# A change to a kernel

A Trainium2 kernel in raw Bass. Each change is traced through the code before it is run; then its result is given, and at the end why.

## The inputs

The reference program's inputs, by name, type and shape:

~~~text
x: float32 [512, 512]
src: int32 [16896]
dst: int32 [16896]
edge_type_2: int32 [16896]
L0_gnn_Wq: float32 [512, 512]
L0_gnn_bq: float32 [512]
L0_gnn_Wk: float32 [512, 512]
L0_gnn_bk: float32 [512]
L0_gnn_Wv: float32 [512, 512]
L0_gnn_bv: float32 [512]
L0_gnn_Wo: float32 [512, 512]
L0_gnn_bo: float32 [512]
L0_gnn_W1: float32 [512, 1024]
L0_gnn_b1: float32 [1024]
L0_gnn_W2: float32 [1024, 512]
L0_gnn_b2: float32 [512]
L0_gnn_g1: float32 [512]
L0_gnn_be1: float32 [512]
L0_gnn_g2: float32 [512]
L0_gnn_be2: float32 [512]
L1_gnn_lin_W: float32 [512, 512]
L1_gnn_lin_b: float32 [512]
L1_gnn_lin_a: float32 [512]
L1_gnn_conv_W1: float32 [2, 512, 512]
L1_gnn_conv_b1: float32 [2, 512]
L1_gnn_conv_a: float32 [2]
L1_gnn_conv_W2: float32 [2, 512, 512]
L1_gnn_conv_b2: float32 [2, 512]
L1_gnn_bn_gamma: float32 [2, 512]
L1_gnn_bn_beta: float32 [2, 512]
L2_gnn_W: float32 [512, 512]
L2_gnn_b: float32 [512]
L3_gnn_basis1: float32 [30, 512, 512]
L3_gnn_att1: float32 [2, 30]
L3_gnn_gate_w1: float32 [2, 512, 1]
L3_gnn_root1: float32 [512, 512]
L3_gnn_bias1: float32 [512]
L3_gnn_basis2: float32 [30, 512, 512]
L3_gnn_att2: float32 [2, 30]
L3_gnn_gate_w2: float32 [2, 512, 1]
L3_gnn_root2: float32 [512, 512]
L3_gnn_bias2: float32 [512]
~~~

## The kernel

This version passes the check below. Parts that the changes do not touch are left out, as marked.

~~~python
from contextlib import ExitStack
import concourse.bass as bass
import numpy as np
from concourse import mybir
F32 = mybir.dt.float32
F32R = mybir.dt.float32r
BF16 = mybir.dt.bfloat16
F16 = mybir.dt.float16
I32 = mybir.dt.int32
ALU = mybir.AluOpType
ACT = mybir.ActivationFunctionType
P = 128
N = 512
D = 512
C = D // P
HEADS = 8
HD = D // HEADS
# ... lines 18 to 33 left out
RELS = 2
KB = C * BASES
Q = RELS * C
COLT = 4
UNITS = P // COLT
BATCH = 4
BATCHES = UNITS // BATCH
# ... lines 41 to 53 stand in the diff
    COLS[_name] = sum(n for _, n in COLS.values()), _n
NCOLS = sum(n for _, n in COLS.values())
def build(nc, x, src, dst, etype, weights, rows, cols, alphas, att, basis, scratch, out):
    with ExitStack() as ctx:
        def sb(name, shape, dt=F32):
            return ctx.enter_context(nc.sbuf_tensor(name, shape, dt))
        names = {}
        def sem(name):
            if name not in names:
                names[name] = ctx.enter_context(nc.semaphore(name))
            return names[name]
        bank = [ctx.enter_context(nc.psum_tensor(f"bank{i}", [P, N], F32)) for i in range(8)]
        def places(first, then):
            with ExitStack() as early:
                a = [early.enter_context(nc.sbuf_tensor(*t)) for t in first]
            return a + [ctx.enter_context(nc.sbuf_tensor(*t)) for t in then]
# ... lines 70 to 77 stand in the diff
            [("vr", [P, C, D], F32), ("adjT", [P, C, N], F32)],
            [("G0_hi", [P, C, D], F32R), ("G0_lo", [P, C, D], F32R)])
        s01, gated0_hi, gated0_lo = places(
            [("s01", [P, 2 * C, D], F32)],
            [("gated0_hi", [P, C, D], F32R), ("gated0_lo", [P, C, D], F32R)])
        s0, s1 = s01[:, 0:C, :], s01[:, C:2 * C, :]
        bring, w_hi, w_lo = places(
            [("bring", [P, BATCH, COLT, D], F32)],
            [("w_hi", [P, 2 * C, D], F32R), ("w_lo", [P, 2 * C, D], F32R)])
# ... lines 87 to 94 stand in the diff
             ("unused", [P, 2 * C * D - C * N // 2 - C * N // 2 - 11 * ECH], F32)],
            [("gated1_hi", [P, C, D], F32R), ("gated1_lo", [P, C, D], F32R)])
        x_hi, x_lo = gated1_hi, gated1_lo
# ... lines 98 to 119 left out
            at = COLS[name][0]
            return colsb[:, at + i:at + i + n]
# ... lines 122 to 135 stand in the diff
            return 2 * C + 2 * c + use - 1 if use in (2, 3) else use * C + c + 1
        def blk(t, c):
            return slice(c * t, (c + 1) * t)
        with nc.Block() as block:
            @block.sync
            def _(sp):
# ... lines 142 to 168 left out
                for c in range(C):
                    sp.wait_ge(sem("rel1_out_sum"), c + 1)
                    sp.dma_start(out[:, c, :], hr[:, c, :]).then_inc(sem("out_stored"), 16)
                sp.wait_ge(sem("out_stored"), 16 * C)
            @block.gpsimd
            def _(pool):
                pool.memset(attw[:, :, :], 0.0).then_inc(sem("att_zero"), 1)
                pool.iota(iota[:, :], [[1, N]], base=0, channel_multiplier=0,
                          allow_small_or_imprecise_dtypes=True).then_inc(sem("iota"), 1)
                pool.memset(zeros[:, :], 0.0).then_inc(sem("zeros"), 1)
                pool.memset(ones[:, :], 1.0).then_inc(sem("ones"), 1)
                pool.memset(ident[:, :], 0.0).then_inc(sem("ident0"), 1)
# ... lines 181 to 196 stand in the diff
                    pool.dma_start(row(name), rows[i, :].partition_broadcast(P)).then_inc(
                        sem(f"row_slot{i % RSLOTS}_loaded"), 16)
                def load_w(layer):
                    for par in range(2):
                        pool.wait_ge(sem(f"w_stored{par}"), (layer + 1) * (BATCHES // 2) * COLT * 16)
# ... lines 202 to 223 stand in the diff
            @block.scalar
            def _(act):
# ... lines 226 to 228 left out
                def relu_norm(use, c, done):
                    root(use, c)
                    act.wait_ge(sem(f"nbias{use}"), c + 1)
                    act.activation(hr[:, c, :], xr[:, c, :], ACT.Relu, scale=st(use, c, 9),
                                   bias=st(use, c, 10)).then_inc(sem(done), 1)
# ... lines 234 to 243 stand in the diff
                        b = u // BATCH
                        act.wait_ge(sem("basis_used"), u + 1)
                        if b >= 2 and u % BATCH == 0:
                            act.wait_ge(sem(f"w_stored{b % 2}"), (b // 2) * COLT * 16)
                        act.copy(stage[:, b % 2, u % BATCH, :], bank[6 + u % 2][:, :]).then_inc(
                            sem("stage_ready"), 1)
                def qk_take(t):
                    which, c = divmod(t, C)
                    if which == 0:
                        act.wait_ge(sem("bq8"), 1)
                        act.wait_ge(sem("q_psum"), c + 1)
                        act.activation(qT[:, c, :], bank[c][:, :], ACT.Identity, scale=HD ** -0.5,
                                       bias=bq8[:, c:c + 1]).then_inc(sem("q"), 1)
                    else:
                        take("k", kT[:, c, :], c, col("bk", c))
                def distances(i):
# ... lines 260 to 262 left out
                    act.activation(distance[:, i % 2, :], iota[:, 0:P], ACT.Abs, scale=-1.0,
                                   bias=dst_lo[:, n:n + 1]).then_inc(sem("distance"), 1)
# ... lines 265 to 297 left out
                for it in range(2 * C):
                    for half in range(2):
                        act.wait_ge(sem("centred"), 2 * it + half + 1)
# ... lines 301 to 306 stand in the diff
                    act.copy(s0[:, c, :], bank[c][:, :]).then_inc(sem("ao"), 1)
                root(1, 0)
                root(1, 1)
                turn("adjT", adjT, 0)
                turn("adjT", adjT, 1)
                root(1, 2)
                turn("adjT", adjT, 2)
# ... lines 314 to 331 stand in the diff
                                   bias=st(4 + l, c, 11)).then_inc(sem(f"bn{l}"), 1)
                def x3_hi(c):
                    act.wait_ge(sem("x3_psum"), c + 1)
# ... lines 335 to 344 stand in the diff
                    root(4 + l, 1)
                    batch_norm(l, 0)
                    take(f"c2_{l}", s1[:, 2, :], 2, col("c2b", l * C + 2))
                    root(4 + l, 2)
                    batch_norm(l, 1)
                    take(f"c2_{l}", s1[:, 3, :], 3, col("c2b", l * C + 3))
                    if l == 0:
                        batch_norm(0, 2)
                        root(4, 3)
                        x3_hi(0)
# ... lines 355 to 366 stand in the diff
                        root(5, 3)
# ... lines 368 to 373 left out
                for c in range(C):
# ... lines 375 to 377 left out
                    act.activation(hr[:, c, :], xr[:, c, :], ACT.Relu, scale=gcn_s[:, c, 3:4],
                                   bias=gcn_s[:, c, 4:5]).then_inc(sem("h_gcn"), 1)
                    act.wait_ge(sem("h_gcn"), c + 1)
                    act.copy(x_hi[:, c, :], hr[:, c, :]).then_inc(sem("h_gcn_hi"), 1)
# ... lines 382 to 388 stand in the diff
                    act.activation(gate[:, layer, c, :], bank[4 + c % 2][:, 0:RELS], ACT.Sigmoid).then_inc(
                        sem("sigmoid"), 1)
                def gated(layer, c):
                    act.wait_ge(sem("sigmoid"), layer * C + c + 1)
                    for rel, g in enumerate((gated0_hi, gated1_hi)):
                        act.activation(g[:, c, :], hr[:, c, :], ACT.Copy,
                                       scale=gate[:, layer, c, rel:rel + 1]).then_inc(sem("gated_hi"), 1)
                def G_hi(layer, rel):
                    for c in range(C):
                        act.wait_ge(sem(f"G{rel}_psum"), layer * C + c + 1)
                        act.copy((G0_hi, G1_hi)[rel][:, c, :], bank[rel * C + c][:, :]).then_inc(sem("G_hi"), 1)
                def split_w(layer, rel):
                    if layer:
                        act.wait_ge(sem("rel_psum"), C)
                    else:
# ... lines 404 to 409 stand in the diff
                                   bias=st(7, c, 10)).then_inc(sem("h_rel0"), 1)
# ... lines 411 to 413 left out
                turn("relT0", hT, 0)
# ... lines 415 to 448 left out
            def _(dve):
                steps = [0]
                def step(ins):
                    steps[0] += 1
                    ins.then_inc(sem("dve_step"), 1)
                    return steps[0]
                def after(n):
                    dve.wait_ge(sem("dve_step"), n)
# ... lines 457 to 496 left out
                    dve.wait_ge(sem("v_psum"), c + 1)
# ... lines 498 to 557 left out
                NH = N // 2
# ... lines 559 to 561 left out
                def take_scores(it, half):
                    half_n, m = divmod(it, C)
                    if it >= 2 and half == 0:
                        dve.wait_ge(sem("pv_used"), it - 1)
                    if it < C:
                        dve.wait_ge(sem("mask"), m + 1)
                    for q in range(2 * half, 2 * half + 2):
                        h0 = 4 * (q // 2) + q % 2
                        dve.wait_ge(sem("scores_psum"), it * 4 + q + 1)
                        dve.tensor_tensor(scores_of(it)[:, h0:h0 + 3:2, :],
# ... lines 572 to 577 stand in the diff
                for it in range(2 * C):
                    sc = scores_of(it)
                    dve.wait_ge(sem("scores"), 4 * it + 4)
                    if it:
                        dve.wait_ge(sem("probs"), it)
# ... lines 583 to 601 left out
                def affine_norm(use, t, c, g, be, dest, done):
                    dve.wait_ge(sem("var_inverse"), norms(use, c))
# ... lines 604 to 609 stand in the diff
                dve.wait_ge(sem("ident"), 1)
                for c in range(C):
                    after(step(dve.tensor_tensor(qT[:, c, :], cnt[:, 0, c, :], cnt[:, 1, c, :], ALU.add)))
                    dve.tensor_tensor(qT[:, c, blk(P, c)], qT[:, c, blk(P, c)], ident[:, :],
                                      ALU.add).then_inc(sem("adj"), 1)
# ... lines 615 to 621 left out
                for c in range(C):
                    dve.wait_ge(sem("o_psum"), c + 1)
                    dve.wait_ge(sem("h_plus_bo"), c + 1)
                    after(step(dve.tensor_tensor(vr[:, c, :], bank[c][:, :], hr[:, c, :], ALU.add)))
# ... lines 626 to 631 stand in the diff
                for c in range(C):
                    dve.wait_ge(sem("h0"), c + 1)
                    dve.tensor_tensor(xr[:, c, :], xr[:, c, :], row("be2"), ALU.add).then_inc(sem("x_plus"), 1)
                dve.wait_ge(sem("adjT"), C)
                for c in range(C):
                    dve.tensor_copy(adjT_r[:, c, :], adjT[:, c, :]).then_inc(sem("adjT_r"), 1)
                def split(x, c, done):
# ... lines 639 to 645 stand in the diff
                    norm_stats(2, hr[:, c, :], c)
                    dve.wait_ge(sem("x_plus"), c + 1)
                    affine_norm(2, hr[:, c, :], c, "g2", xr[:, c, :], xr[:, c, :], "x1")
                    dve.wait_ge(sem("x1"), c + 1)
                    norm_stats(3, xr[:, c, :], c)
# ... lines 651 to 657 stand in the diff
                                                        ALU.min, ALU.mult)))
# ... lines 659 to 664 stand in the diff
                                                 ALU.mult)))
                    after(step(dve.tensor_scalar(st(4 + l, c, 11), st(4 + l, c, 6), st(4 + l, c, 10), -1.0,
                                                 ALU.mult, ALU.mult)))
                    dve.tensor_scalar(st(4 + l, c, 11), st(4 + l, c, 11), col("bet", l * C + c), None,
                                      ALU.add).then_inc(sem(f"bnb{l}"), 1)
                def x3_lo(c):
                    dve.wait_ge(sem("x3_hi"), c + 1)
                    dve.tensor_tensor(x_lo[:, :, blk(P, c)], bank[4 + c % 2][:, :].rearrange("p (f n) -> p f n", f=C),
                                      x_hi[:, :, blk(P, c)].bitcast(F32), ALU.subtract).then_inc(sem("x3"), 1)
                for l in range(2):
                    for c in range(C):
# ... lines 676 to 683 stand in the diff
                            norm_stats(4 + l, s1[:, c, :], c)
                        if l == 0 and c == C:
                            x3_lo(0)
# ... lines 687 to 694 stand in the diff
                        dve.tensor_tensor(xr[:, c, :], xr[:, c, :], bank[4 + c % 2][:, :], ALU.add).then_inc(
# ... lines 696 to 698 left out
                    if 1 <= c <= C:
                        dve.wait_ge(sem("dinv"), 1)
                        dve.wait_ge(sem("rstd"), norms(6, c - 1))
                        scale, bias = gcn_s[:, c - 1, 3:4], gcn_s[:, c - 1, 4:5]
                        after(step(dve.tensor_scalar(scale, st(6, c - 1, 9), gcn_s[:, c - 1, 2:3], None, ALU.mult)))
                        dve.tensor_scalar(bias, st(6, c - 1, 6), scale, -1.0, ALU.mult, ALU.mult).then_inc(
                            sem("gcn_nb"), 1)
                    if c >= 2:
                        dve.wait_ge(sem("h_gcn_hi"), c - 1)
# ... lines 708 to 713 stand in the diff
                                                        ALU.mult, ALU.add)))
                    after(step(dve.scalar_tensor_tensor(s1[:, c, :], s0[:, c, :], 0.01, s0[:, c, :], ALU.mult,
                                                        ALU.max)))
                    dve.wait_ge(sem("h_gcn"), c + 1)
                    dve.tensor_tensor(xr[:, c, :], xr[:, c, :], s1[:, c, :], ALU.add).then_inc(sem("x6"), 1)
# ... lines 719 to 725 left out
                def gated_lo(layer, c):
                    for rel, (hi, lo) in enumerate(((gated0_hi, gated0_lo), (gated1_hi, gated1_lo))):
                        dve.wait_ge(sem("gated_hi"), (layer * C + c) * RELS + rel + 1)
                        dve.scalar_tensor_tensor(lo[:, c, :], hr[:, c, :], gate[:, layer, c, rel:rel + 1],
                                                 hi[:, c, :].bitcast(F32), ALU.mult, ALU.subtract).then_inc(
                                                     sem(f"gated{rel}"), 1)
                def G_lo(layer, rel):
                    hi, lo = ((G0_hi, G0_lo), (G1_hi, G1_lo))[rel]
                    for c in range(C):
                        dve.wait_ge(sem("G_hi"), (layer * RELS + rel) * C + c + 1)
                        dve.tensor_tensor(lo[:, c, :], bank[rel * C + c][:, :], hi[:, c, :].bitcast(F32),
                                          ALU.subtract).then_inc(sem(f"G{rel}"), 1)
                def split_w(layer, rel):
                    dve.wait_ge(sem("w_hi"), layer * RELS + rel + 1)
                    dve.tensor_tensor(w_lo[:, blk(C, rel), :], qkw[:, blk(C, rel), :],
                                      w_hi[:, blk(C, rel), :].bitcast(F32), ALU.subtract).then_inc(
# ... lines 742 to 748 stand in the diff
                G_lo(0, 0)
                split_w(0, 1)
                for c in range(C):
                    dve.wait_ge(sem("h_rel0"), c + 1)
                    dve.tensor_tensor(xr[:, c, :], xr[:, c, :], row("bias2"), ALU.add).then_inc(
# ... lines 754 to 759 left out
                    after(step(dve.tensor_tensor(hr[:, c, :], bank[c][:, :], row("bias1"), ALU.add)))
# ... lines 761 to 776 left out
            def _(pe):
                def turn(src, c, ready, done, free=None):
                    pe.wait_ge(sem(ready), c + 1)
                    if c >= 2:
                        pe.wait_ge(sem(done), c - 1)
                    elif free:
                        pe.wait_ge(sem(free), C)
                    for f in range(C):
                        mm = pe.transpose(bank[4 + c % 2][:, blk(P, f)], src[:, c, blk(P, f)], ident[:, :])
                    mm.then_inc(sem(done + "_psum"), 1)
                unit = iter(range(2 * UNITS))
                def units(n):
                    for u in (next(unit) for _ in range(n)):
# ... lines 790 to 796 left out
                        for j in range(COLT):
                            mm = pe.matmul(bank[6 + u % 2][32 * j:32 * j + 32, :], attw[0:KB, u // UNITS, :],
# ... lines 799 to 801 left out
                IN_PAIRS = [(c, k) for k in range(C) for c in (0, 1)] + [(c, k) for c in (2, 3) for k in range(C)]
                BY_TILE = [(c, k) for c in range(C) for k in range(C)]
                ALL_BANKS = [(c, k) for k in range(C) for c in range(C)]
                def products(lhs, rhs, ready, done, order=IN_PAIRS, kn=C, cs=range(C), t0=0):
                    seen = 0
                    for c, k in order:
                        if c not in cs:
                            continue
                        need = max(k, c) + 1
                        if ready and need > seen:
                            pe.wait_ge(sem(ready), need + t0)
                            seen = need
# ... lines 814 to 827 stand in the diff
                        for c, k in order:
                            if c not in cs:
                                continue
                            need = (k if order is ALL_BANKS else max(k, c)) + 1
                            if ready and need > seen:
                                seen = need
                                pe.wait_ge(sem(ready), seen)
                            for i, x in enumerate((x_hi, x_lo)):
                                mm = pe.matmul(bank[c][:, :], x[:, k, blk(P, c)].bitcast(dt), counts[:, k, :],
# ... lines 837 to 901 left out
                NH = N // 2
# ... lines 903 to 918 left out
                for it in range(2 * C):
# ... lines 920 to 926 left out
                    pe.wait_ge(sem("probs"), it + 1)
                    for h in range(HEADS):
                        at = HD * (h % 2)
                        mm = pe.matmul(bank[h // 2][at:at + HD, blk(NH, half_n)], vr[:, m, blk(HD, h)],
                                       sc[:, h, :], start=(m == 0), stop=(m == C - 1), skip_group_check=True)
                    mm.then_inc(sem("pv_used"), 1)
                stage_row("o", s0, "ao", "o_psum")
                for c in range(C):
                    turn(qT, c, "adj", "adjT")
                units(2)
# ... lines 937 to 962 stand in the diff
                turn(hr, 2, "h2", "hT2")
                lin_tile(2)
                turn(hr, 3, "h2", "hT2")
# ... lines 966 to 973 stand in the diff
                turn(s1, 0, "bn0", "x3", "hT2")
                turn(s1, 1, "bn0", "x3", "hT2")
                units(2)
                aggregate_column(0)
                turn(s1, 2, "bn0", "x3")
                aggregate_column(1)
                turn(s1, 3, "bn0", "x3")
# ... lines 981 to 988 stand in the diff
                for c in range(C):
                    if c >= 2:
                        pe.wait_ge(sem("x5"), c - 1)
                    for f in range(C):
                        mm = pe.transpose(bank[4 + c % 2][:, blk(P, f)], s1[:, f, blk(P, c)], ident[:, :])
                    mm.then_inc(sem("x4_psum"), 1)
                    if c == 1:
                        units(2)
# ... lines 997 to 1003 stand in the diff
                        mm = pe.matmul(bank[4 + c % 2][:, 0:RELS], hT[:, k, blk(P, c)],
                                       col(f"gw{layer + 1}", k * RELS, RELS), start=(k == 0), stop=(k == C - 1))
                    mm.then_inc(sem("gates_psum"), 1)
                def G(layer, rel, ks):
                    parts = ((gated0_hi, gated0_lo), (gated1_hi, gated1_lo))[rel]
                    def rounds(dt, counts):
                        for k in ks:
                            pe.wait_ge(sem(f"gated{rel}"), layer * C + k + 1)
                            for f in range(C):
                                if k == 0 and layer and not rel:
# ... lines 1014 to 1028 stand in the diff
                    for k in range(C):
                        pe.matmul(bank[c][:, :], hT[:, k, blk(P, c)], w[:, k, :], start=(k == 0), stop=False)
# ... lines 1031 to 1033 left out
                    for rel, (g_hi, g_lo) in enumerate(((G0_hi, G0_lo), (G1_hi, G1_lo))):
                        for k in range(C):
                            for a, b in ((g_hi, w_hi), (g_hi, w_lo), (g_lo, w_hi)):
                                mm = pe.matmul(bank[c][:, :], a[:, k, blk(P, c)], b[:, rel * C + k, :],
# ... lines 1038 to 1082 left out
    weights = np.stack([_chunked(w) for w in (
        i["L0_gnn_Wq"], i["L0_gnn_Wk"], i["L0_gnn_Wv"], i["L0_gnn_Wo"], w1[:, :D], w1[:, D:], w2[:D], w2[D:],
        i["L1_gnn_lin_W"].T, conv1[0].T, conv2[0].T, conv1[1].T, conv2[1].T,
        i["L2_gnn_W"], i["L3_gnn_root1"], i["L3_gnn_root2"])])
# ... lines 1087 to 1110 left out
~~~

## The check

Each version is built for the chip and then run in the instruction-level simulator with its race detector on. The run must end, and the outputs must be finite and agree with the reference within bounds. A version can fail by a data race, a semaphore race, a deadlock, NaN or inf, wrong values, a read of memory that it has not written, or a refusal by the build. The simulator fills memory that was never written with NaN and refuses most reads of bytes that still belong to an earlier tile.

## Change 1, to the kernel above

~~~diff
--- before.py
+++ after.py
@@ -41,13 +41,20 @@
 EARLY_UNITS = 8
 WEIGHTS = ("q", "k", "v", "o", "f1a", "f1b", "f2a", "f2b", "lin",
            "c1_0", "c2_0", "c1_1", "c2_1", "gcn", "root1", "root2")
-WSLOTS = 4
-LAST_READ = {"q": ("q_psum", C), "k": ("k_psum", C), "v": ("v_psum", C), "o": ("o_psum", C),
-             "f1a": ("ff1_psum", C), "f1b": ("ff1_psum", 2 * C), "f2a": ("ff2_psum", C),
-             "f2b": ("ff2_psum", C), "lin": ("lin_psum", C), "c1_0": ("c1_0_psum", C),
-             "c2_0": ("c2_0_psum", C), "c1_1": ("c1_1_psum", C)}
+PLACE = {"q": 0, "k": 1, "v": 2, "o": 3, "f1a": "hT", "f1b": "hT", "f2a": "hT", "f2b": 0, "lin": 1,
+         "c1_0": "hT", "c2_0": "hT", "c1_1": "hT", "c2_1": "hT", "gcn": "hT", "root1": 2, "root2": 3}
+PARTS = {"f1a": (0, "k_psum", C), "f1b": (1, "o_psum", C), "lin": (1, "ff1_psum", 2 * C),
+         "c1_0": (0, "ff2_psum", C), "c2_0": (1, "lin_psum", C), "c1_1": (0, "c1_0_psum", C),
+         "c2_1": (1, "c2_0_psum", C), "gcn": (0, "c1_1_psum", C)}
+IN_PARTS = tuple(PARTS)
+LAST_READ = {"f1a": ("v_psum", C), "f1b": ("weight_parts", C), "f2a": ("weight_parts", 2 * C),
+             "f2b": ("ff1_psum", C), "lin": ("ff1_psum", C), "c1_0": ("ff2_psum", C),
+             "c2_0": ("weight_parts", 4 * C), "c1_1": ("weight_parts", 5 * C),
+             "c2_1": ("weight_parts", 6 * C), "gcn": ("weight_parts", 7 * C),
+             "root1": ("c2_1_psum", C), "root2": ("c2_1_psum", C)}
+T_ORDER = ("h1T", "hT2", "agg0", "agg1", "agg2")
 ROWS = ("bv", "bo", "g1", "be1", "b2", "g2", "be2", "lin_b", "lin_a", "gcn_b", "bias1", "bias2")
-RSLOTS = 6
+RSLOTS = 5
 COLS = {}
 for _name, _n in (("bq", C), ("bk", C), ("b1", 2 * C), ("c1b", 2 * C), ("c2b", 2 * C), ("gam", 2 * C),
                   ("bet", 2 * C), ("gw1", RELS * C), ("gw2", RELS * C)):
@@ -70,8 +77,9 @@
         xr = sb("xr", [P, C, D])
         hr = sb("hr", [P, C, D])
         hT = sb("hT", [P, C, D])
-        qkw, _, adjT_r = places(
-            [("qkw", [P, 2 * C, D], F32)], [("adj_part", [P, C, N], F32), ("adjT_r", [P, C, N], F32R)])
+        qkw, hT_hi, hT_lo = places(
+            [("qkw", [P, 2 * C, D], F32)], [("hT_hi", [P, C, D], F32R), ("hT_lo", [P, C, D], F32R)])
+        adjT_r = sb("adjT_r", [P, C, N], F32R)
         qT, kT = qkw[:, 0:C, :], qkw[:, C:2 * C, :]
         cnt = sb("cnt", [P, 2, C, N])
         vr, adjT, G0_hi, G0_lo = places(
@@ -87,8 +95,11 @@
         stage, G1_hi, G1_lo = places(
             [("stage", [P, 2, BATCH, D], F32)],
             [("G1_hi", [P, C, D], F32R), ("G1_lo", [P, C, D], F32R)])
-        wring01, cnt_r = places([("wring01", [P, 2, C, D], F32)], [("cnt_r", [P, 2, C, N], F32R)])
-        wring23 = sb("wring23", [P, 2, C, D])
+        wring01, w0_hi, w0_lo = places(
+            [("wring01", [P, 2, C, D], F32)], [("w0_hi", [P, C, D], F32R), ("w0_lo", [P, C, D], F32R)])
+        wring23, w1_hi, w1_lo = places(
+            [("wring23", [P, 2, C, D], F32)], [("w1_hi", [P, C, D], F32R), ("w1_lo", [P, C, D], F32R)])
+        cnt_r = (w0_hi, w0_lo)
         softmax_tmp, mask, edge_i, dst_part, edge_f, edge_w, _, gated1_hi, gated1_lo = places(
             [("softmax_tmp", [P, C, N // 2], F32), ("mask", [P, C, N], BF16), ("edge_i", [P, 3, ECH], I32),
              ("dst_part", [P, 2, ECH], I32), ("edge_f", [P, 5, ECH], F32), ("edge_w", [P, ECH], I32),
@@ -122,14 +133,16 @@
         def row(name):
             return rring[:, ROWS.index(name) % RSLOTS, :]
         def weight(name):
-            slot = WEIGHTS.index(name) % WSLOTS
-            return (wring01 if slot < 2 else wring23)[:, slot % 2, :, :]
+            slot = PLACE[name]
+            return hT[:, :, :] if slot == "hT" else (wring01, wring23)[slot // 2][:, slot % 2, :, :]
+        def weight_parts(name):
+            return ((w0_hi, w0_lo), (w1_hi, w1_lo))[PARTS[name][0]]
         def need_row(eng, name):
             i = ROWS.index(name)
             eng.wait_ge(sem(f"row_slot{i % RSLOTS}_loaded"), 16 * (i // RSLOTS + 1))
         def need_weight(eng, name):
-            i = WEIGHTS.index(name)
-            eng.wait_ge(sem(f"weight_slot{i % WSLOTS}_loaded"), 16 * (i // WSLOTS + 1))
+            place = [w for w in WEIGHTS if PLACE[w] == PLACE[name]]
+            eng.wait_ge(sem(f"weight_{PLACE[name]}_loaded"), 16 * (place.index(name) + 1))
         def st(use, c, a, b=None):
             return stat[:, use, c, a:(a + 1 if b is None else b)]
         def norms(use, c):
@@ -181,16 +194,16 @@
                 pool.wait_ge(sem("ident0"), 1)
                 pool.affine_select(out=ident[:, :], in_=ident[:, :], compare_op=ALU.not_equal, fill=1.0,
                                    base=0, pattern=[[-1, P]], channel_multiplier=1).then_inc(sem("ident"), 1)
-                for i in range(WSLOTS):
-                    pool.dma_start(weight(WEIGHTS[i]), weights[i]).then_inc(sem(f"weight_slot{i}_loaded"), 16)
+                for i in range(4):
+                    pool.dma_start(weight(WEIGHTS[i]), weights[i]).then_inc(sem(f"weight_{i}_loaded"), 16)
                 for i in range(RSLOTS):
                     pool.dma_start(row(ROWS[i]), rows[i, :].partition_broadcast(P)).then_inc(
                         sem(f"row_slot{i}_loaded"), 16)
                 def load_weight(name):
                     i = WEIGHTS.index(name)
-                    last, tiles = LAST_READ[WEIGHTS[i - WSLOTS]]
+                    last, tiles = LAST_READ[name]
                     pool.wait_ge(sem(last), tiles)
-                    pool.dma_start(weight(name), weights[i]).then_inc(sem(f"weight_slot{i % WSLOTS}_loaded"), 16)
+                    pool.dma_start(weight(name), weights[i]).then_inc(sem(f"weight_{PLACE[name]}_loaded"), 16)
                 def load_row(name, last):
                     i = ROWS.index(name)
                     pool.wait_ge(sem(last), C)
@@ -202,22 +215,21 @@
                     if layer:
                         pool.wait_ge(sem("w_lo"), RELS)
                     else:
-                        pool.wait_ge(sem("agg2_psum"), C)
+                        pool.wait_ge(sem("gcn_psum"), C)
                     pool.dma_start(qkw[:, :, :], scratch[layer]).then_inc(sem("w_loaded"), 16)
-                for n in ("f1a", "f1b", "f2a"):
+                load_row("g2", "v")
+                load_weight("f1a")
+                load_row("be2", "h_plus_bo")
+                load_weight("f1b")
+                load_row("lin_b", "h1")
+                load_row("lin_a", "h1")
+                load_weight("f2a")
+                load_row("gcn_b", "h1_plus_b2")
+                for n in ("f2b", "lin", "c1_0"):
                     load_weight(n)
-                load_row("be2", "v")
-                load_row("lin_b", "h_plus_bo")
-                load_weight("f2b")
-                load_row("lin_a", "h1")
-                load_row("gcn_b", "h1")
-                load_row("bias1", "h1_plus_b2")
-                load_weight("lin")
-                load_weight("c1_0")
-                load_weight("c2_0")
-                load_weight("c1_1")
-                load_row("bias2", "x1")
-                for n in ("c2_1", "gcn", "root1", "root2"):
+                load_row("bias1", "x1")
+                load_row("bias2", "x_plus")
+                for n in ("c2_0", "c1_1", "c2_1", "gcn", "root1", "root2"):
                     load_weight(n)
                 load_w(0)
                 load_w(1)
@@ -234,10 +246,20 @@
                 def turn(done, dest, c):
                     act.wait_ge(sem(done + "_psum"), c + 1)
                     act.copy(dest[:, :, blk(P, c)],
-                             bank[4 + c % 2][:, :].rearrange("p (f n) -> p f n", f=C)).then_inc(sem(done), 1)
+                             bank[4 + c % 2][:, :].rearrange("p (f n) -> p f n", f=C)).then_inc(
+                                 sem("T_hi" if done in T_ORDER else done), 1)
+                def split_weight(name):
+                    need_weight(act, name)
+                    act.wait_ge(sem(PARTS[name][1]), PARTS[name][2])
+                    if name == "c1_0":
+                        act.wait_ge(sem("weight_parts"), 3 * C)
+                    for k in range(C):
+                        act.copy(weight_parts(name)[0][:, k, :], weight(name)[:, k, :]).then_inc(
+                            sem("weight_hi"), 1)
                 def take(done, dest, c, bias=0.0, func=ACT.Identity, b=None):
                     act.wait_ge(sem(done + "_psum"), c + 1)
-                    act.activation(dest, bank[c % C][:, :], func, bias=bias).then_inc(sem(b or done), 1)
+                    act.activation(dest, bank[c % C][:, :], func, bias=bias).then_inc(
+                        sem("T_hi" if done in T_ORDER else b or done), 1)
                 unit = iter(range(2 * UNITS))
                 def stage_units(n):
                     for u in (next(unit) for _ in range(n)):
@@ -301,6 +323,8 @@
                         sc = s01[:, (it % 2) * C + 2 * half:(it % 2) * C + 2 * half + 2, :]
                         act.activation(sc, sc, ACT.Exp).then_inc(sem("exped"), 1)
                     stage_units(BATCH)
+                    if it == 0:
+                        split_weight("f1a")
                 stage_units(2)
                 act.wait_ge(sem("pv_used"), 2 * C)
                 for c in range(C):
@@ -314,18 +338,21 @@
                 turn("adjT", adjT, 3)
                 root(1, 3)
                 stage_units(2)
-                for c in range(C):
-                    turn("h1T", hT, c)
+                split_weight("f1b")
+                for c in range(C):
+                    turn("h1T", hT_hi, c)
                 for t in range(2 * C):
                     take("ff1", s01[:, t, :], t, col("b1", t), ACT.Relu)
+                split_weight("lin")
                 for c in range(C):
                     root(2, c)
                     if c == C - 1:
-                        turn("hT2", hT, 0)
-                        turn("hT2", hT, 1)
+                        turn("hT2", hT_hi, 0)
+                        turn("hT2", hT_hi, 1)
                     relu_norm(3, c, "h2")
-                turn("hT2", hT, 2)
-                turn("hT2", hT, 3)
+                split_weight("c1_0")
+                turn("hT2", hT_hi, 2)
+                turn("hT2", hT_hi, 3)
                 def batch_norm(l, c):
                     act.wait_ge(sem(f"bnb{l}"), c + 1)
                     act.activation(s1[:, c, :], s1[:, c, :], ACT.Relu, scale=st(4 + l, c, 10),
@@ -335,10 +362,12 @@
                     act.copy(x_hi[:, :, blk(P, c)],
                              bank[4 + c % 2][:, :].rearrange("p (f n) -> p f n", f=C)).then_inc(sem("x3_hi"), 1)
                 for c in range(C):
-                    take("agg0", hT[:, c, :], c)
+                    take("agg0", hT_hi[:, c, :], c)
+                split_weight("c2_0")
                 for l in range(2):
                     for c in range(C):
                         take(f"c1_{l}", s0[:, c, :], c, col("c1b", l * C + c), b=f"c1_{l}_sum")
+                    split_weight("gcn" if l else "c1_1")
                     take(f"c2_{l}", s1[:, 0, :], 0, col("c2b", l * C))
                     take(f"c2_{l}", s1[:, 1, :], 1, col("c2b", l * C + 1))
                     root(4 + l, 0)
@@ -355,12 +384,13 @@
                         x3_hi(1)
                         batch_norm(0, 3)
                         stage_units(2)
-                        take("agg1", hT[:, 0, :], 0)
+                        take("agg1", hT_hi[:, 0, :], 0)
                         x3_hi(2)
-                        take("agg1", hT[:, 1, :], 1)
+                        take("agg1", hT_hi[:, 1, :], 1)
                         x3_hi(3)
-                        take("agg1", hT[:, 2, :], 2)
-                        take("agg1", hT[:, 3, :], 3)
+                        take("agg1", hT_hi[:, 2, :], 2)
+                        take("agg1", hT_hi[:, 3, :], 3)
+                        split_weight("c2_1")
                         stage_units(2)
                     else:
                         batch_norm(1, 2)
@@ -382,7 +412,7 @@
                     if c == 0:
                         stage_units(2)
                 for c in range(C):
-                    take("agg2", hT[:, c, :], c)
+                    take("agg2", hT_hi[:, c, :], c)
                 stage_units(2)
                 def gates(layer, c):
                     act.wait_ge(sem("gates_psum"), layer * C + c + 1)
@@ -404,6 +434,7 @@
                         act.wait_ge(sem("basis_used"), 2 * UNITS)
                     act.wait_ge(sem("w_loaded"), 16 * (layer + 1))
                     act.copy(w_hi[:, blk(C, rel), :], qkw[:, blk(C, rel), :]).then_inc(sem("w_hi"), 1)
+                act.wait_ge(sem("weight_parts"), len(IN_PARTS) * C)
                 def relu7(c):
                     act.wait_ge(sem("nbias7"), c + 1)
                     act.activation(hr[:, c, :], xr[:, c, :], ACT.Relu, scale=st(7, c, 9),
@@ -572,6 +603,22 @@
                                           bank[4 + q % 2][:, :].rearrange("p (a n) -> p a n", a=2),
                                           mask[:, m, blk(NH, half_n)].unsqueeze(1).to_broadcast([P, 2, NH]),
                                           ALU.mult).then_inc(sem("scores"), 1)
+                def split_weight(name):
+                    hi, lo = weight_parts(name)
+                    i = IN_PARTS.index(name)
+                    for k in range(C):
+                        dve.wait_ge(sem("weight_hi"), i * C + k + 1)
+                        dve.tensor_tensor(lo[:, k, :], weight(name)[:, k, :], hi[:, k, :].bitcast(F32),
+                                          ALU.subtract).then_inc(sem("weight_parts"), 1)
+                def T_lo(done, c):
+                    dve.wait_ge(sem("T_hi"), T_ORDER.index(done) * C + c + 1)
+                    if done in ("h1T", "hT2"):
+                        dve.tensor_tensor(hT_lo[:, :, blk(P, c)],
+                                          bank[4 + c % 2][:, :].rearrange("p (f n) -> p f n", f=C),
+                                          hT_hi[:, :, blk(P, c)].bitcast(F32), ALU.subtract).then_inc(sem(done), 1)
+                    else:
+                        dve.tensor_tensor(hT_lo[:, c, :], bank[c][:, :], hT_hi[:, c, :].bitcast(F32),
+                                          ALU.subtract).then_inc(sem(done), 1)
                 take_scores(0, 0)
                 take_scores(0, 1)
                 need_row(dve, "bo")
@@ -604,6 +651,7 @@
                     after(step(dve.scalar_tensor_tensor(t, t, st(use, c, 6), row(g), ALU.subtract, ALU.mult)))
                     dve.wait_ge(sem("rstd"), norms(use, c))
                     dve.scalar_tensor_tensor(dest, t, st(use, c, 9), be, ALU.mult, ALU.add).then_inc(sem(done), 1)
+                split_weight("f1a")
                 for c in range(C):
                     dve.wait_ge(sem("hT0_psum"), c + 1)
                     dve.tensor_tensor(hr[:, c, :], hr[:, c, :], row("bo"), ALU.add).then_inc(sem("h_plus_bo"), 1)
@@ -626,6 +674,9 @@
                     norm_stats(1, vr[:, c, :], c)
                     affine_norm(1, vr[:, c, :], c, "g1", row("be1"), vr[:, c, :], "h1")
                 for c in range(C):
+                    T_lo("h1T", c)
+                split_weight("f1b")
+                for c in range(C):
                     dve.wait_ge(sem("h1T_psum"), c + 1)
                     dve.tensor_tensor(vr[:, c, :], vr[:, c, :], row("b2"), ALU.add).then_inc(sem("h1_plus_b2"), 1)
                 need_row(dve, "be2")
@@ -639,7 +690,11 @@
                     after(step(dve.tensor_copy(x_hi[:, c, :], x[:, c, :])))
                     dve.tensor_tensor(x_lo[:, c, :], x[:, c, :], x_hi[:, c, :].bitcast(F32),
                                       ALU.subtract).then_inc(sem(done), 1)
-                for c in range(C):
+                split_weight("lin")
+                for c in range(C):
+                    if c == C - 1:
+                        T_lo("hT2", 0)
+                        T_lo("hT2", 1)
                     dve.wait_ge(sem("ff2_psum"), c + 1)
                     dve.wait_ge(sem("h1_plus_b2"), c + 1)
                     after(step(dve.tensor_tensor(hr[:, c, :], bank[c][:, :], vr[:, c, :], ALU.add)))
@@ -651,7 +706,11 @@
                     nbias(3, c)
                 need_row(dve, "lin_b")
                 need_row(dve, "lin_a")
-                for c in range(C):
+                T_lo("hT2", 2)
+                T_lo("hT2", 3)
+                for c in range(C):
+                    if c == 1:
+                        split_weight("c1_0")
                     dve.wait_ge(sem("lin_psum"), c + 1)
                     after(step(dve.tensor_tensor(s1[:, c, :], bank[c][:, :], row("lin_b"), ALU.add)))
                     after(step(dve.scalar_tensor_tensor(s0[:, c, :], s1[:, c, :], 0.0, row("lin_a"),
@@ -659,6 +718,9 @@
                     after(step(dve.scalar_tensor_tensor(vr[:, c, :], s1[:, c, :], 0.0, s0[:, c, :], ALU.max,
                                                         ALU.add)))
                     split(vr, c, "x2")
+                for c in range(C):
+                    T_lo("agg0", c)
+                split_weight("c2_0")
                 def batch_scale(l, c):
                     dve.wait_ge(sem("rstd"), norms(4 + l, c))
                     after(step(dve.tensor_scalar(st(4 + l, c, 10), st(4 + l, c, 9), col("gam", l * C + c), None,
@@ -676,8 +738,10 @@
                         dve.wait_ge(sem(f"c1_{l}_sum"), c + 1)
                         after(step(dve.tensor_scalar(vr[:, c, :], s0[:, c, :], 0.0, alph[:, l:l + 1], ALU.min,
                                                      ALU.mult)))
-                        dve.scalar_tensor_tensor(s0[:, c, :], s0[:, c, :], 0.0, vr[:, c, :], ALU.max,
-                                                 ALU.add).then_inc(sem(f"c1_{l}"), 1)
+                        after(step(dve.scalar_tensor_tensor(vr[:, c, :], s0[:, c, :], 0.0, vr[:, c, :], ALU.max,
+                                                            ALU.add)))
+                        split(vr, c, f"c1_{l}")
+                    split_weight("gcn" if l else "c1_1")
                     for c in range(C + 1):
                         if c < C:
                             dve.wait_ge(sem(f"c2_{l}"), c + 1)
@@ -687,8 +751,13 @@
                         if c:
                             batch_scale(l, c - 1)
                     if l == 0:
+                        x3_lo(1)
+                        x3_lo(2)
+                        T_lo("agg1", 0)
+                        x3_lo(3)
                         for c in range(1, C):
-                            x3_lo(c)
+                            T_lo("agg1", c)
+                        split_weight("c2_1")
                 for c in range(C + 2):
                     if c < C:
                         dve.wait_ge(sem("x4_psum"), c + 1)
@@ -708,6 +777,8 @@
                         dve.tensor_tensor(x_lo[:, c - 2, :], hr[:, c - 2, :], x_hi[:, c - 2, :].bitcast(F32),
                                           ALU.subtract).then_inc(sem("h_gcn_parts"), 1)
                 need_row(dve, "gcn_b")
+                for c in range(C):
+                    T_lo("agg2", c)
                 for c in range(C):
                     dve.wait_ge(sem("gcn_psum"), c + 1)
                     after(step(dve.scalar_tensor_tensor(s0[:, c, :], bank[c][:, :], gcn_s[:, c, 2:3], row("gcn_b"),
@@ -742,7 +813,7 @@
                                           sem("w_lo"), 1)
                 dve.wait_ge(sem("gcn_psum"), C)
                 for rel in range(RELS):
-                    dve.tensor_copy(cnt_r[:, rel, :, :], cnt[:, rel, :, :]).then_inc(sem("cnt_r"), 1)
+                    dve.tensor_copy(cnt_r[rel][:, :, :], cnt[:, rel, :, :]).then_inc(sem("cnt_r"), 1)
                 for c in range(C):
                     gated_lo(0, c)
                 split_w(0, 0)
@@ -814,14 +885,30 @@
                         mm = pe.matmul(bank[c][:, :], lhs(k, c), rhs(k, c), start=(k == 0), stop=(k == kn - 1))
                         if k == kn - 1:
                             mm.then_inc(sem(done), 1)
-                def stage_T(wname, rhs, ready, done, **kw):
-                    need_weight(pe, wname)
-                    w = weight(wname)
-                    products(lambda k, c: w[:, k, blk(P, c)], lambda k, c: rhs[:, k, :], ready, done, **kw)
+                def parts_tile(a, b, c, k, kc, t_major):
+                    for i, j in ((0, 0), (0, 1), (1, 0)):
+                        lhs, rhs = (b[j], a[i]) if t_major else (a[i], b[j])
+                        mm = pe.matmul(bank[c][:, :], lhs[:, k, blk(P, kc)], rhs[:, k, :],
+                                       start=(k == 0 and i == j), stop=(k == C - 1 and i == 1))
+                    return mm
+                def need_parts(wname):
+                    pe.wait_ge(sem("weight_parts"), (IN_PARTS.index(wname) + 1) * C)
+                def parts_stage(wname, x, ready, done, order=None, t_major=True):
+                    need_parts(wname)
+                    seen = 0
+                    for c, k in order or IN_PAIRS:
+                        need = max(k, c) + 1
+                        if ready and need > seen:
+                            pe.wait_ge(sem(ready), need)
+                            seen = need
+                        mm = parts_tile(x, weight_parts(wname), c, k, c, t_major)
+                        if k == C - 1:
+                            mm.then_inc(sem(done), 1)
                 def stage_row(wname, lhs, ready, done, **kw):
                     need_weight(pe, wname)
                     w = weight(wname)
                     products(lambda k, c: lhs[:, k, blk(P, c)], lambda k, c: w[:, k, :], ready, done, **kw)
+                hT_parts, x_parts = (hT_hi, hT_lo), (x_hi, x_lo)
                 def aggregate(ready, done, order=IN_PAIRS, cs=range(C)):
                     def both(dt, counts):
                         seen = 0
@@ -937,26 +1024,26 @@
                 for c in range(C):
                     turn(vr, c, "h1", "h1T", "adjT")
                 pe.wait_ge(sem("h1T"), C)
-                stage_T("f1a", hT, None, "ff1_psum", order=BY_TILE)
-                stage_T("f1b", hT, "ff1", "ff1_psum", order=BY_TILE)
+                parts_stage("f1a", hT_parts, None, "ff1_psum", order=BY_TILE)
+                parts_stage("f1b", hT_parts, "ff1", "ff1_psum", order=BY_TILE)
                 need_weight(pe, "f2a")
                 need_weight(pe, "f2b")
                 w_a, w_b = weight("f2a"), weight("f2b")
                 for c in range(C):
+                    if c == C - 1:
+                        turn(hr, 0, "h2", "hT2", "h1T")
+                        turn(hr, 1, "h2", "hT2", "h1T")
                     for k in range(2 * C):
                         pe.wait_ge(sem("ff1"), max(k + 1, C + c + 1))
                         mm = pe.matmul(bank[c][:, :], s01[:, k, blk(P, c)], (w_a if k < C else w_b)[:, k % C, :],
                                        start=(k == 0), stop=(k == 2 * C - 1))
                     mm.then_inc(sem("ff2_psum"), 1)
-                turn(hr, 0, "h2", "hT2", "h1T")
-                turn(hr, 1, "h2", "hT2", "h1T")
-                need_weight(pe, "lin")
+                need_parts("lin")
                 def lin_tile(c):
                     pe.wait_ge(sem("hT2"), c + 1)
                     pe.wait_ge(sem("x1"), c + 1)
                     for k in range(C):
-                        mm = pe.matmul(bank[c][:, :], hT[:, k, blk(P, c)], weight("lin")[:, k, :],
-                                       start=(k == 0), stop=(k == C - 1))
+                        mm = parts_tile(hT_parts, weight_parts("lin"), c, k, c, False)
                     mm.then_inc(sem("lin_psum"), 1)
                 lin_tile(0)
                 lin_tile(1)
@@ -966,8 +1053,8 @@
                 lin_tile(3)
                 pe.wait_ge(sem("adjT_r"), C)
                 aggregate("x2", "agg0_psum")
-                stage_T("c1_0", hT, "agg0", "c1_0_psum")
-                stage_T("c2_0", s0, "c1_0", "c2_0_psum")
+                parts_stage("c1_0", hT_parts, "agg0", "c1_0_psum")
+                parts_stage("c2_0", x_parts, "c1_0", "c2_0_psum")
                 def aggregate_column(c):
                     pe.wait_ge(sem("x3"), c + 1)
                     aggregate(None, "agg1_psum", order=BY_TILE, cs=(c,))
@@ -981,8 +1068,8 @@
                 aggregate_column(2)
                 aggregate_column(3)
                 units(2)
-                stage_T("c1_1", hT, "agg1", "c1_1_psum")
-                stage_T("c2_1", s0, "c1_1", "c2_1_psum")
+                parts_stage("c1_1", hT_parts, "agg1", "c1_1_psum")
+                parts_stage("c2_1", x_parts, "c1_1", "c2_1_psum")
                 units(4)
                 pe.wait_ge(sem("bn1"), C)
                 pe.wait_ge(sem("x3"), C)
@@ -997,7 +1084,7 @@
                 units(2)
                 aggregate("h_gcn_parts", "agg2_psum", order=ALL_BANKS)
                 units(2)
-                stage_row("gcn", hT, "agg2", "gcn_psum")
+                parts_stage("gcn", hT_parts, "agg2", "gcn_psum", t_major=False)
                 def gates(layer, c):
                     pe.wait_ge(sem(f"relT{layer}"), c + 1)
                     for k in range(C):
@@ -1014,15 +1101,15 @@
                                     pe.wait_ge(sem("rel0_out"), f + 1)
                                 for i, g in enumerate(parts):
                                     mm = pe.matmul(bank[rel * C + f][:, :], g[:, k, blk(P, f)].bitcast(dt),
-                                                   counts[:, rel, k, :], start=(k == 0 and i == 0),
+                                                   counts[:, k, :], start=(k == 0 and i == 0),
                                                    stop=(k == C - 1 and i == 1))
                                 if k == C - 1:
                                     mm.then_inc(sem(f"G{rel}_psum"), 1)
                     with pe.If(fits < 1):
-                        rounds(F32, cnt)
+                        rounds(F32, cnt[:, rel, :, :])
                     with pe.Else():
                         pe.wait_ge(sem("cnt_r"), RELS)
-                        rounds(F32R, cnt_r)
+                        rounds(F32R, cnt_r[rel])
                 def rel_tile(layer, c):
                     w = weight(f"root{layer + 1}")
                     pe.wait_ge(sem("G0"), layer * C + c + 1)
~~~

### Trace

1. The diff, hunk by hunk.
- Constants: `PLACE`, `PARTS`, `LAST_READ`, `T_ORDER` are new; `RSLOTS` goes from 6 to 5.
- Buffers: `hT_hi`/`hT_lo` overlay `qkw`; `adjT_r` gets its own 8 KiB; `w0_*` overlay `wring01`, `w1_*` overlay `wring23`; `cnt_r` becomes the pair `(w0_hi, w0_lo)`.
- Helpers: `weight`, `weight_parts` and `need_weight` go by place.
- Pool: new load order; `load_w(0)` waits `gcn_psum`.
- ACT: `split_weight` copies count `weight_hi`; `turn` and `take` count `T_hi` for names in `T_ORDER`; the hi half goes to `hT_hi`.
- DVE: `split_weight` counts `weight_parts`; `T_lo` writes `hT_lo` and increments `h1T`, `hT2`, `agg*`; the c1 result goes through `split` into `x_hi`/`x_lo`.
- PE: `parts_tile` and `parts_stage` run three products; two `hT2` turns move ahead of the last ff2 tile.

2. Weight places. `f1a` loads into `hT` after `v_psum` 4. Its parts go over q and k after `k_psum` 4. `f1b` loads after `weight_parts` 4, and its parts go over v and o after `o_psum` 4. `f2a` loads after `weight_parts` 8. `f2b` and `lin` go into slots 0 and 1, the bytes of `w0_hi` and `w0_lo`, after `ff1_psum` 4, when the last `f1a` product has finished. `lin` parts fill `w1_*` after `ff1_psum` 8. `c1_0` parts cover slots 0 and 1 after `ff2_psum` 4 and `weight_parts` 12, so both raw copies are spent. `c2_0`, `c1_1`, `c2_1` and `gcn` alternate with waits on `lin_psum`, `c1_0_psum`, `c2_0_psum` and `c1_1_psum`. `root1` and `root2` cover `w1_*` after `c2_1_psum` 4. Each overwrite has its wait.

3. Rows with five slots. `g2` (index 5) takes slot 0 after `v`, `be2` slot 1 after `h_plus_bo`, `lin_b` and `lin_a` slots 2 and 3 after `h1`, `gcn_b` slot 4 after `h1_plus_b2`, `bias1` slot 0 after `x1`, `bias2` slot 1 after `x_plus`. Each names the last use of the row it replaces. The `need_row` for `g2` is not among the printed lines, so it stays open without a guess.

4. `hT_hi` over `qT`. `qT` last holds the adjacency, which PE transposes. ACT runs `turn("adjT", adjT, 3)` before `turn("h1T", hT_hi, 0)`, and that turn waits `adjT_psum` 4. `kT`, under `hT_lo`, was last read by score products ahead of these transposes; the Trainium skill on TensorE says that matmuls start and complete in program order. Closed.

5. The h1T phase. PE `turn(vr, 2, ...)` waits `h1T` 1, which DVE now gives after reading bank 4, so the bank is not rewritten early. ACT: `split_weight("f1b")`, then four turns, giving `T_hi` 4. DVE: four `T_lo`, then `split_weight("f1b")`, giving `weight_parts` 8. ACT's hi copies need only the load, `o_psum` and nothing later on DVE. PE passes `h1T` 4, `f1a` at `weight_parts` 4 and `f1b` at 8. No cycle here.

6. Space. The growth is 8192 bytes for `adjT_r` less 2048 for one row slot. Several allocations are left out, so the total cannot be formed.

7. The hT2 phase: can the three engines advance together? PE, for c = 0, 1, 2, issues the ff2 tiles. At c = 3 it first runs `turn(hr, 0, "h2", "hT2", "h1T")` and the turn for 1; these need `h2` 1 and 2 and `h1T` 4. Then it issues tile 3 and raises `ff2_psum` to 4. `h2` 1 and 2 come from ACT's `relu_norm(3, 0, ...)` and `relu_norm(3, 1, ...)`, which run in its trips c = 0 and 1. PE therefore gets through.

8. ACT in the same phase. Trips 0 to 2 are `root(2, c)` then `relu_norm(3, c, "h2")`. Trip 3 is `root(2, 3)`, then `turn("hT2", hT_hi, 0)`, which waits `hT2_psum` 1 and raises `T_hi` to 5, then the turn for 1. So `T_hi` 5 comes only after `root(2, 3)` has passed on ACT, whose queue is strict FIFO by the Trainium skill's page on PSUM.

9. What does `root(2, 3)` need? Its body is among the left-out lines, but its role is fixed by printed ones. `affine_norm` waits `sem("var_inverse")` at `norms(use, c)`, uses the statistics, then waits `sem("rstd")` at `norms(use, c)` before reading `st(use, c, 9)`. `relu_norm` calls `root(use, c)` before it uses `st(use, c, 9)` as scale. So `root` makes the reciprocal root of that tile's variance, and needs `norm_stats(2, hr[:, 3, :], 3)`, an instruction group on DVE.

10. DVE in the same phase. After `split_weight("lin")`, trips 0 to 2 wait `ff2_psum` c + 1, add, call `norm_stats(2, ...)`, `affine_norm(2, ...)` and `norm_stats(3, ...)`. Trip 3 begins with
`if c == C - 1: T_lo("hT2", 0)`. That waits `T_hi` at `T_ORDER.index("hT2") * C + 0 + 1` = 1·4 + 1 = 5. Only afterwards does it reach `dve.wait_ge(sem("ff2_psum"), 4)` and `norm_stats(2, ..., 3)`.

11. Can another increment lift `T_hi` from 4 to 5? The names in `T_ORDER` are counted only by ACT's `turn` and `take`; the four h1T turns gave 4, and the next in ACT's order is the hT2 turn after `root(2, 3)`. So DVE holds at `T_hi` ≥ 5, ACT holds in `root(2, 3)` for statistics that DVE issues after that hold, and the cycle is closed on every schedule. In the old code DVE had no wait on the turns, so the same ACT order was harmless.

12. Later places, briefly. `x_hi` in `split(vr, c, "c1_0")` is written after `c1_0_psum`, behind the aggregate's reads of it. `load_w(0)` behind `gcn_psum` 4 follows the last read of `hT_hi` and `hT_lo`. `w0_*` as `cnt_r` is written after `gcn_psum` 4. None of these would be met before step 11.

13. Weighing: the cycle of step 11 needs no particular timing and lies midway in the kernel, with nothing found ahead of it. The unseen body of `root` is an inference, and its consumer lines leave it little room. The forecast is a hang at the last trip of the ff2 norm loop.

Verdict before the run: it deadlocks (chance of passing: 4 in 100).

### Result

The version deadlocked.

~~~text
DeadlockException: Deadlock detected!
simulate(): machine quiescent with 12 timeline(s) still parked — deadlock:
  Core 0: DVE waits for ACT, ACT waits for DVE.
  The program has branches, so an instruction said to be still to come may never run.
  Core 0: DVE is stuck at I-2271 (TensorTensor, kernel.py:616): T_hi (Sem170) is 4 and must be >= 5. ACT I-1002 (TensorCopy, kernel.py:248) would add 1, but comes 1 instruction after I-1000, where ACT is stuck; 15 more instructions would add to it.
  Core 0: ACT is stuck at I-1000 (Activation, kernel.py:240): var_inverse (Sem144) is 14 and must be >= 15. DVE I-2284 (Reciprocal, kernel.py:520) would add 1, but comes 7 instructions after I-2271, where DVE is stuck; 17 more instructions would add to it.
  Core 0: PL is stuck at I-331 (DMACopy, kernel.py:210): x1 (Sem138) is 3 and must be >= 4. DVE I-2290 (TensorScalarPtr, k
~~~

## Trying a fix

Steps 8 to 11 found it: DVE holds at `T_hi` 4 of 5, ACT in `root(2, 3)` at `var_inverse` 14 of 15. A repair must let ACT's two early turns precede that root; this also keeps DVE's early `T_lo` calls. The PL line is cut.

~~~diff
--- before.py
+++ after.py
@@ -346,8 +346,8 @@
                 split_weight("lin")
                 for c in range(C):
-                    root(2, c)
                     if c == C - 1:
                         turn("hT2", hT_hi, 0)
                         turn("hT2", hT_hi, 1)
+                    root(2, c)
                     relu_norm(3, c, "h2")
                 split_weight("c1_0")
~~~

PE's two turns need `h2` 2 and `h1T` 4, both given before trip 3, so ACT reaches `T_hi` 6, DVE passes both `T_lo` calls and then feeds `root(2, 3)`. No count changes. The `agg1` and `x3` orders of DVE, ACT and PE were followed and close no cycle. The code after this point has not yet run, so a second fault in the left-out lines or the later weight places remains the main risk. Chance of passing: 85 in 100.

The patched version passed the check.

The run confirms that the swap ends the deadlock and that no second fault was hidden behind it in the simulator; the patched version was not run on a chip. It cures the fault: no wait is removed and none is added. ACT's `root(2, 3)` now stands behind its two turns. Moving DVE's two `T_lo` calls below `norm_stats(2, ...)` in that trip would be another place to mend, not tried; so the "must" in the try was too strong, since the order on ACT is not the only one that could be changed.

## Why change 1 failed

Rule, from the code and the message: a wait must not stand ahead, on its own in-order queue, of an instruction that the awaited engine needs before it can give the awaited increment. The Trainium skill's page on PSUM gives ACT and DVE strict FIFO queues. Before the change DVE had no `T_lo`, so the same ACT order was safe. With these waits a chip would hang too (not run).

The trace in hindsight. The forecast was right. Steps 8 to 11 decided it: ACT's order, `root`'s need, DVE's order, and the lack of another increment for `T_hi`.

Step 9 inferred the left-out body of `root`; the result settles that it waits on DVE's statistics, since ACT is stuck on `var_inverse`.

Step 3 agrees with the printed lines: `bias1` replaces `g2`, whose last printed use is the `affine_norm(2, ...)` that raises `x1`; `gcn_b`, index 9, replaces `b2` in slot 4 after `h1_plus_b2`; and `lin_a`, index 8, replaces `be1` in slot 3 after `h1`.

Step 1 is loose in calling `LAST_READ` new: the old code had a table of that name, which the change rewrites.

Left open at step 3, the `g2` `need_row`, and at step 6, the space total, are no fault here: this build reached simulation, so the space sufficed, and the patched version, which leaves the rows as they are, passed.

To carry over. When a change adds a wait on another engine's result, list what that engine issues before the awaited increment, and check that none of it needs instructions behind the new wait.
